# A change to a kernel

A Trainium2 kernel in raw Bass. Each change is traced through the code before it is run; then its result is given, and at the end why.

## The inputs

From the reference program:

~~~python
kernel_name = 'mk_prb_d1_jaxref_r8_8f3465'
~~~

The reference program's inputs, by name, type and shape:

~~~text
L0_attn_x: float32 [4, 512, 128]
L0_attn_g1: float32 [128]
L0_attn_b1: float32 [128]
L0_attn_Wqkv_a: float32 [128, 384]
L0_attn_bqkv_a: float32 [384]
L0_attn_Wp_a: float32 [128, 128]
L0_attn_bp_a: float32 [128]
L0_attn_Wqkv_s: float32 [128, 384]
L0_attn_bqkv_s: float32 [384]
L0_attn_Wo_s: float32 [128, 128]
L0_attn_bo_s: float32 [128]
L0_attn_Wo: float32 [128, 128]
L0_attn_bo: float32 [128]
L0_attn_gm: float32 [128]
L0_attn_bm: float32 [128]
L0_attn_W1: float32 [128, 512]
L0_attn_b1m: float32 [512]
L0_attn_W2: float32 [512, 128]
L0_attn_b2m: float32 [128]
L0_ffn_weight: float32 [128, 128]
L0_ffn_bias: float32 [128]
~~~

## The kernel

This version passes the check below. Parts that the changes do not touch are left out, as marked.

~~~python
from contextlib import ExitStack
import concourse.bass as bass
from concourse import mybir
P = 128
H = 16
E = 8
C = 128
VW = 32
NPROD = 6
KROWS = NPROD * E
CROWS = 3
KPAD = 96
NEG = -1e30
LN_EPS = 1e-5
DEN_EPS = 1e-6
ELU_SHIFT = 1e-4
FP8_MAX = 448.0
AMAX_MIN = 1e-12
FP8_MIN_NORMAL = 2.0 ** -6
FP8_ROUND = 1.5 * 2.0 ** 20
EXPONENT_BITS = 0x7F800000
ALU = mybir.AluOpType
ACT = mybir.ActivationFunctionType
# ... lines 24 to 27 left out
AX_X = mybir.AxisListType.X
QA, KA, QS, KS = range(4)
def attention_block_kernel(nc, x, g1, b1, Wqkv_a, bqkv_a, Wp_a, bp_a, Wqkv_s, bqkv_s, Wo_s, bo_s,
                           Wo, bo, gm, bm, W1, b1m, W2, b2m, ffn_w, ffn_b, out):
    B, L, D = x.shape
    N = L // C
    F = W1.shape[1]
    FC = F // P
    SCALE = float(E) ** -0.5
    assert D == P and H * E == D and B % 2 == 0
    RUNS = [(0, 3), (3, 2), (5, 1)]
    QUERIES = (QA, QS)
    SOFT = [(0, 0, 8), (0, 8, 8)] + [(m, 4 * g, 4) for m in range(1, N) for g in range(4)]
    NT = len(SOFT)
    LAST_TILE = {m: max(i for i, t in enumerate(SOFT) if t[0] == m) for m in range(N)}
    PREP_LINEAR = ["xTa", "xTb", f"p{KS}", f"p{QS}"]
    PREP_REST = [f"p{QA}", f"p{KA}", "vs", "kn"]
    LINEAR = ["l1nat", "l0T", "cTa", "l2nat", "l1T", "l3nat", "l2T", "l3T", "cTb"]
    MISC = {
# ... lines 47 to 51 left out
    SLOT = {stage: {name: i for i, name in enumerate(names)} for stage, names in MISC.items()}
    M_START, M_LOOP, M_END = len(MISC["start"]), len(MISC["loop"]), len(MISC["end"])
    M_ALL = M_START + (B - 1) * M_LOOP + M_END
    assert M_START % 2 == M_LOOP % 2 == M_END % 2 == 0
    PA = 4
    N_LIN = 2 * N
    SC_ORDER = [("lin", i) for i in range(PA)]
# ... lines 59 to 61 left out
    SC_SLOT = {use: i for i, use in enumerate(SC_ORDER)}
    NSC = len(SC_ORDER)
    assert NSC % 2 == 0
    N_ACC = 2 * N
    LAG = 3
    DVE_MASKS = (5, 8, 11)
    KEEP = 3e38
    with ExitStack() as ctx:
        def sb(name, shape, dt=F32):
            return ctx.enter_context(nc.sbuf_tensor(name, shape, dt))
        def sem(name):
            return ctx.enter_context(nc.semaphore(name))
# ... lines 74 to 94 left out
        xn_all = sb("xn_all", [P, B, N, P])
        xh_all = sb("xh_all", [P, B, N, P])
# ... lines 97 to 100 left out
        mv = sb("mv", [P, B * N, 2])
        var = sb("var", [P, B * N])
        sd = sb("sd", [P, B * N])
        rs = sb("rs", [P, B * N])
# ... lines 105 to 116 left out
        parts = [sb(f"parts{i}", [P, 3, L], BF16) for i in range(4)]
        rest = sb("rest", [P, 4, L])
# ... lines 119 to 134 left out
        oT = sb("oT", [P, 2, L])
        x1_all = xh_all
        c_rest = rest[0:H, 0, :]
        wp = pa_all[:, 2, 0:2 * P].rearrange("p (a d) -> p a d", a=2)
        wpT = pa_all[:, 2, 2 * P:4 * P].rearrange("p (a d) -> p a d", a=2)
# ... lines 140 to 148 left out
        o_sb = k_lin
        q_e = rest
        sc = [ctx.enter_context(nc.psum_tensor(f"sc{i}", [P, 1024], F32)) for i in range(2)]
        acc = [ctx.enter_context(nc.psum_tensor(f"acc{i}", [P, 512], F32)) for i in range(2)]
        misc = [ctx.enter_context(nc.psum_tensor(f"misc{i}", [P, 512], F32)) for i in range(2)]
# ... lines 154 to 162 left out
        sd_ready = sem("sd_ready")
        shift_ready = sem("shift_ready")
        xh_ready = sem("xh_ready")
        bias_ready = sem("bias_ready")
        pre_ready = sem("pre_ready")
        pre_full = sem("pre_full")
        amax_ready = sem("amax_ready")
        quantised = sem("quantised")
        xh_loaded = sem("xh_loaded")
        misc_full = sem("misc_full")
        sc_full = sem("sc_full")
        acc_full = sem("acc_full")
        c_ready = sem("c_ready")
        c_copied = sem("c_copied")
        xh_rest_ready = sem("xh_rest_ready")
        rs_ready = sem("rs_ready")
        xn_rest_ready = sem("xn_rest_ready")
        min_ready = sem("min_ready")
        exp_ready = sem("exp_ready")
        phi_ready = sem("phi_ready")
        state_ready = sem("state_ready")
        pa_used = sem("pa_used")
        tiles_taken = sem("tiles_taken")
        loads_begun = sem("loads_begun")
        lin_masked = sem("lin_masked")
        masked = sem("masked")
        dve_masked = sem("dve_masked")
# ... lines 190 to 195 left out
        misc_drained = [sem("misc_drained0"), sem("misc_drained1")]
        sc_drained = [sem("sc_drained0"), sem("sc_drained1")]
        acc_drained = [sem("acc_drained0"), sem("acc_drained1")]
        parts_ready = [sem(f"parts_ready{i}") for i in range(4)]
        scratch_written = [sem(f"scratch_written{i}") for i in range(4)]
        stacked = [sem(f"stacked{i}") for i in range(4)]
        scratch = [nc.dram_tensor(f"scratch{i}", (3, E, H, L), BF16, kind="Internal").ap() for i in range(4)]
# ... lines 203 to 207 left out
        early = [
            (w_cols[:, KS, :], Wqkv_s[:, P:2 * P]), (w_cols[:, QS, :], Wqkv_s[:, 0:P]),
            (w_nat[:, P:2 * P], Wqkv_s[:, 2 * P:3 * P]), (w_nat[:, 2 * P:3 * P], Wqkv_s[:, P:2 * P]),
            (w_cols[:, QA, :], Wqkv_a[:, 0:P]), (w_cols[:, KA, :], Wqkv_a[:, P:2 * P]),
            (w_nat[:, 0:P], Wqkv_a[:, 2 * P:3 * P]),
            (b_nat[:, P:2 * P], bqkv_s[2 * P:3 * P].partition_broadcast(P)),
# ... lines 214 to 224 left out
        EARLY_ALL = 16 * (len(early) + len(early_cols))
        LATE_ALL = 16 * (len(late) + len(late_cols))
        PRE_FULL = 4
        SC_MLP = 1 + B * (NSC // 2) + 2
        CONST_EARLY = 5
        CONST_ALL = 11
        class Use:
            def __init__(self, stage, b, name):
# ... lines 233 to 235 left out
                self.bank = misc[slot % 2]
                self.drained = misc_drained[slot % 2]
                if stage == "loop":
                    self.count_full = b * M_LOOP + (before + slot + 1)
                    self.count_open = b * (M_LOOP // 2) + (before // 2 + slot // 2)
                else:
                    self.count_full = before + slot + 1
                    self.count_open = before // 2 + slot // 2
                self.count_drained = self.count_open + 1
        def wait_misc_full(eng, it, name):
            eng.wait_ge(misc_full, Use(*it, name).count_full)
        def wait_misc_drained(eng, it, name):
            use = Use(*it, name)
            eng.wait_ge(use.drained, use.count_drained)
        def sc_of(use):
            return sc[SC_SLOT[use] % 2]
        def wait_sc_full(eng, b, use):
            eng.wait_ge(sc_full, b * NSC + SC_SLOT[use] + 1)
        def wait_sc_drained(eng, b, use):
            u = SC_SLOT[use]
            eng.wait_ge(sc_drained[u % 2], b * (NSC // 2) + u // 2 + 2)
        def unit(u):
            return f"{'ls'[u // N]}{u % N}"
        def apart(eng):
            eng.wait_ge(const_ready, 1)
        block = ctx.enter_context(nc.Block())
        @block.sync
        def _(sp):
            sp.dma_start(xn_all[:, 0, :, :], x_dram[0]).then_inc(x_loaded[0], 16)
            for dst, src in early:
                sp.dma_start(dst, src).then_inc(early_loaded, 16)
            for b in range(1, B):
                sp.dma_start(xn_all[:, b, :, :], x_dram[b]).then_inc(x_loaded[b], 16)
            for dst, src in late:
                sp.dma_start(dst, src).then_inc(late_loaded, 16)
            for dst, src in late_cols:
                sp.dma_start(dst, src.rearrange("(k p) -> p k", p=P), allow_slow_non_contiguous=True)\
                  .then_inc(late_loaded, 16)
            def load_tokens(b):
                sp.wait_ge(xh_rest_ready, 1)
                sp.wait_ge(xh_ready, 2)
                sp.dma_start(xh[:, :, :], xh_all[:, b, :, :]).then_inc(xh_loaded, 16)
            def write_parts(i, b, first=False):
                apart(sp)
                sp.wait_ge(parts_ready[i], b + 1)
                if b is not 0:
                    sp.sem_inc(loads_begun, 1)
                    sp.wait_ge(stacked[i], 16 * len(RUNS) * b)
                for part in range(3):
                    sp.dma_start(scratch[i][part].rearrange("e h t -> h e t"), parts[i][:, part, :])\
                      .then_inc(scratch_written[i], 16)
            def load_stack(i, b):
                apart(sp)
                sp.wait_ge(scratch_written[i], 16 * 3 * (b + 1))
                for run, (g, n) in enumerate(RUNS):
                    if i in QUERIES:
                        src = scratch[i][run:run + 1].rearrange("a e h t -> a e (h t)").to_broadcast([n, E, H * L])
                    else:
                        src = scratch[i][0:n].rearrange("a e h t -> (a e) (h t)")
                    sp.dma_start(stack[i][g * E:(g + n) * E, :, :].rearrange("r h t -> r (h t)"), src)\
                      .then_inc(stacked[i], 16)
            def load_maxima(b, half):
                apart(sp)
                sp.wait_ge(c_ready, 2 * b + half + 1)
                tokens = slice(half * L // 2, (half + 1) * L // 2)
                for r in range(CROWS):
                    sp.dma_start(stack[QA][KPAD + r:KPAD + r + 1, :, tokens], c_parts[:, r, tokens])\
                      .then_inc(c_stacked[half], 16)
            sp.wait_ge(stacks_cleared, 4)
            for pair in ((KS, QS), (QA, KA)):
                for i in pair:
                    write_parts(i, 0, first=True)
# ... lines 308 to 310 left out
            with sp.Fori(0, B - 1) as b:
                load_tokens(b + 1)
                for i in (QA, KA):
                    load_stack(i, b)
                load_maxima(b, 0)
                write_parts(KS, b + 1)
                load_maxima(b, 1)
                write_parts(QS, b + 1)
                apart(sp)
                wait_sc_full(sp, b, ("lin", N_LIN - 1))
                sp.sem_inc(loads_begun, 1)
# ... lines 322 to 346 left out
        def _(pool):
# ... lines 348 to 353 left out
            for tile, value in small:
                pool.memset(tile[tuple(slice(None) for _ in tile.shape)], value).then_inc(const_set, 1)
            for i, word in ((KS, 0), (QS, 0), (QA, 0), (KA, 0x3F803F80)):
                pool.memset(stack[i][:, :, :].rearrange("p h t -> p (h t)").bitcast(U32), word)\
                    .then_inc(stacks_cleared, 1)
# ... lines 359 to 372 left out
                .then_inc(const_ready, 1)
            pool.affine_select(out=mask_win[:, :, 1, :], in_=mask_win[:, :, 1, :], pattern=[[0, 2], [-1, C]],
                               compare_op=ALU.is_ge, fill=NEG, base=0, channel_multiplier=1)\
                .then_inc(const_ready, 1)
            pool.affine_select(out=mask_first[:, :, :], in_=mask_first[:, :, :], pattern=[[0, 4], [-1, C]],
                               compare_op=ALU.is_ge, fill=NEG, base=0, channel_multiplier=1)\
                .then_inc(const_ready, 1)
            pool.affine_select(out=window[:, 0, :], in_=window[:, 0, :], pattern=[[-1, C]],
                               compare_op=ALU.is_gt, fill=0.0, base=0, channel_multiplier=1).then_inc(const_ready, 1)
            pool.affine_select(out=window[:, 1, :], in_=window[:, 1, :], pattern=[[1, C]],
                               compare_op=ALU.is_ge, fill=0.0, base=0, channel_multiplier=-1)\
                .then_inc(const_ready, 1)
            pool.wait_ge(rs_ready, 1)
            for t in range(2 * N, B * N):
                x_t = xn_all[:, t // N, t % N, :]
                ins = pool.tensor_scalar(x_t, x_t, mv[:, t, 0:1], rs[:, t:t + 1], ALU.subtract, ALU.mult)
            ins.then_inc(xn_rest_ready, 1)
            pool.wait_ge(late_loaded, LATE_ALL)
            pool.tensor_tensor(b_out[:, :], b_out2[:, 0, :], b_out2[:, 1, :], ALU.add).then_inc(const_ready, 1)
            def masks(b, by_dve):
                for t in range(N_LIN):
                    wait_sc_drained(pool, b, ("lin", t))
                    pool.sem_inc(tiles_taken, 1)
                    p = pa[t % PA].rearrange("p (h r) -> p h r", r=C)
                    pool.affine_select(out=p, in_=p, pattern=[[0, 8], [1, C]], compare_op=ALU.is_ge,
                                       fill=0.0, base=0, channel_multiplier=-1).then_inc(lin_masked, 1)
                for i, (m, h0, nh) in enumerate(SOFT):
                    if i in by_dve:
                        continue
                    wait_sc_drained(pool, b, ("exp", i))
                    pool.sem_inc(tiles_taken, 1)
                    k = (N_LIN + i) % PA
                    if m == 0:
                        p = pa[k].rearrange("p (h r) -> p h r", r=C)
                        pool.affine_select(out=p, in_=p, pattern=[[0, nh], [1, C]], compare_op=ALU.is_ge,
                                           fill=0.0, base=0, channel_multiplier=-1).then_inc(masked, 1)
                    else:
                        p = pa[k].rearrange("p (h w r) -> p h w r", w=2, r=C)
                        pool.affine_select(out=p[:, :, 0, :], in_=p[:, :, 0, :], pattern=[[0, nh], [-1, C]],
                                           compare_op=ALU.is_gt, fill=0.0, base=0, channel_multiplier=1)
                        pool.affine_select(out=p[:, :, 1, :], in_=p[:, :, 1, :], pattern=[[0, nh], [1, C]],
                                           compare_op=ALU.is_ge, fill=0.0, base=0, channel_multiplier=-1)\
                            .then_inc(masked, 1)
            with pool.Fori(0, B - 1) as b:
                masks(b, DVE_MASKS)
            masks(B - 1, ())
            with pool.Fori(0, B) as b:
                pool.wait_ge(x_again, 16 * (b + 1))
                pool.tensor_tensor(r3.rearrange("p (n d) -> p n d", d=P), r3.rearrange("p (n d) -> p n d", d=P),
                                   b_out[:, :].rearrange("p (a d) -> p a d", a=1).to_broadcast([P, N, P]),
                                   ALU.add).then_inc(resid_ready, 1)
                pool.wait_ge(resid_ready, b + 1)
                pool.wait_ge(sc_drained[1], SC_MLP + b + 1)
                pool.tensor_tensor(o_sb[:, :], r2, r3, ALU.add).then_inc(out_ready, 1)
        @block.scalar
        def _(act):
            for dst, src in early_cols:
                act.dma_start(dst, src.rearrange("(k p) -> p k", p=P), allow_slow_non_contiguous=True)\
                   .then_inc(early_loaded, 16)
            def root(j, first, last):
                tokens = slice(first * N, last * N)
                act.wait_ge(var_ready, j)
                nc.scalar.activation(sd[:, tokens], var[:, tokens], ACT.Sqrt).then_inc(sd_ready, 1)
            def second_norm(j, first, last):
                act.wait_ge(shift_ready, j)
                for b in range(first, last):
                    for n in range(N):
                        t = b * N + n
                        dst = xh_all[:, b, n, :] if b else xh[:, n, :]
                        ins = nc.scalar.activation(dst, xn_all[:, b, n, :], ACT.Identity,
                                                   scale=rs[:, t:t + 1], bias=shift[:, t:t + 1])
                    ins.then_inc(xh_ready, 1)
            def drain(it, name, dst, src, func=ACT.Copy, **kw):
                use = Use(*it, name)
                act.wait_ge(misc_full, use.count_full)
                nc.scalar.activation(dst, use.bank[src], func, **kw).then_inc(use.drained, 1)
            def turned(it, k):
                half = L // 2
                drain(it, ("xTa", "xTb")[k], xT[:, k * half:(k + 1) * half], (slice(None), slice(0, half)),
                      ACT.Identity, scale=cols[:, 4:5], bias=cols[:, 5:6])
            def project(it, b, i):
                if it[0] != "start":
                    act.wait_ge(parts_ready[i], b)
                drain(it, f"p{i}", f[:, i, :], (slice(None), slice(None)), ACT.Identity,
                      scale=SCALE if i in (QA, QS) else 1.0, bias=gb[:, i:i + 1])
            def exp_min(b, c):
                j = (1, 0, 2)[c]
                act.wait_ge(min_ready, 3 * b + c + 1)
                nc.scalar.activation(phi[:, j, :], phi[:, j, :], ACT.Exp).then_inc(exp_ready, 1)
            def copy_lin(b, t):
                wait_sc_full(act, b, ("lin", t))
                if t >= PA:
                    act.wait_ge(acc_full, b * N + (t - PA) // 2 + 1)
                nc.scalar.activation(pa[t % PA], sc_of(("lin", t))[:, :], ACT.Copy)\
                    .then_inc(sc_drained[SC_SLOT["lin", t] % 2], 1)
            def save_acc(it, b, u):
                if u < N:
                    act.wait_ge(acc_full, b * N + u + 1)
                else:
                    act.wait_ge(pa_used, b * NT + LAST_TILE[u - N] + 1)
                if u >= 2:
                    wait_misc_full(act, it, unit(u - 2) + "nat")
                nc.scalar.activation(acc_s[u % 2][:, :], acc[u % 2][:, :], ACT.Copy)\
                    .then_inc(acc_drained[u % 2], 1)
            def save_T(it, u):
                kind, n = u // N, u % N
                drain(it, unit(u) + "T", oT[:, kind, n * C:(n + 1) * C], (slice(None), slice(0, C)))
            def copy_maxima(it, half):
                use = Use(*it, ("cTa", "cTb")[half])
                act.wait_ge(misc_full, use.count_full)
                sem_done = c_copied if it[0] == "end" and half else use.drained
                nc.scalar.activation(c_f[:, half * L // 2:(half + 1) * L // 2], use.bank[0:H, 0:L // 2], ACT.Copy)\
                    .then_inc(sem_done, 1)
            def attend(it, b):
                more = it[0] == "loop"
                for t in range(PA):
                    copy_lin(b, t)
                    if more and t in (1, 3):
                        turned(it, t // 2)
                copy_lin(b, 4)
                if more:
                    project(it, b + 1, KS)
                copy_lin(b, 5)
                save_acc(it, b, 0)
                if more:
                    exp_min(b + 1, 0)
                copy_lin(b, 6)
                save_acc(it, b, 1)
                copy_lin(b, 7)
                save_acc(it, b, 2)
                if more:
                    project(it, b + 1, QS)
                save_acc(it, b, 3)
                save_T(it, 0)
                copy_maxima(it, 0)
                for n in range(1, N):
                    save_T(it, n)
                copy_maxima(it, 1)
                for i in range(NT + 8):
                    if more and i in (1, 5):
                        exp_min(b + 1, 1 + i // 5)
                    if i < NT:
                        wait_sc_full(act, b, ("exp", i))
                        if i < PA:
                            act.wait_ge(acc_full, b * N + (N_LIN - PA + i) // 2 + 1)
                        else:
                            act.wait_ge(pa_used, b * NT + i - PA + 1)
                        nc.scalar.activation(pa[(N_LIN + i) % PA], sc_of(("exp", i))[:, :], ACT.Exp)\
                            .then_inc(sc_drained[SC_SLOT["exp", i] % 2], 1)
                    if more and i in (0, 1):
                        project(it, b + 1, (QA, KA)[i])
                    for m in range(N):
                        if i == LAST_TILE[m] + LAG + 1:
                            save_acc(it, b, N + m)
                        if i == LAST_TILE[m] + LAG + 5:
                            save_T(it, N + m)
                    if not more and i == LAST_TILE[N - 1] + LAG + 2:
                        root(5, 0, B - 1)
            root(1, 0, 1)
            root(2, 0, 1)
            second_norm(1, 0, 1)
            act.wait_ge(early_loaded, EARLY_ALL)
            act.wait_ge(bias_ready, 2)
            start = ("start", 0)
            turned(start, 0)
            turned(start, 1)
            project(start, 0, KS)
            project(start, 0, QS)
            root(3, 1, B)
            project(start, 0, QA)
            project(start, 0, KA)
            for c in range(2):
                exp_min(0, c)
            act.wait_ge(pre_full, 2)
            for k in range(2):
                nc.scalar.activation(wpT[:, k, :], sc[k][:, 0:P], ACT.Copy).then_inc(sc_drained[k], 1)
            exp_min(0, 2)
            act.wait_ge(pre_full, 4)
            for k in range(2):
                nc.scalar.activation(w_mix[:, k, :], acc[k][:, 0:P], ACT.Copy).then_inc(acc_drained[k], 1)
            root(4, 1, B)
            second_norm(2, 1, 2)
            with act.Fori(0, B - 1) as b:
                attend(("loop", b), b)
            attend(("end", B - 1), B - 1)
            root(6, B - 1, B)
            def turned_quantised(t):
                act.wait_ge(pre_full, PRE_FULL + t + 1)
                width = P if t == 1 else L
                first = max(t - 1, 0) * L
                dst = wqT[:, :] if t == 1 else xqT_all[:, first:first + L]
                nc.scalar.activation(dst, sc[t % 2][:, 0:width // 2].bitcast(BF16), ACT.Copy)\
                    .then_inc(sc_drained[t % 2], 1)
            def gelus(b):
                act.wait_ge(sc_full, NSC * B + b)
                for k in range(FC):
                    act.wait_ge(misc_full, M_ALL + 6 * b + 2 + k)
                    nc.scalar.activation(hid[:, k, :], misc[(1 + k) % 2][:, :], ACT.Gelu, bias=b1c[:, k:k + 1])\
                        .then_inc(misc_drained[(1 + k) % 2], 1)
            for t in range(B):
                turned_quantised(t)
            with act.Fori(0, B - 1) as b:
                gelus(b)
            turned_quantised(B)
            gelus(B - 1)
        @block.vector
        def _(dve):
            done = [0]
            base = [0]
            def step(ins):
                done[0] += 1
                ins.then_inc(dve_step, 1)
                dve.wait_ge(dve_step, base[0] + done[0])
            def rsqrt(tokens, j):
                nc.vector.tensor_scalar(var[:, tokens], mv[:, tokens, 1], LN_EPS, None, ALU.add).then_inc(var_ready, 1)
                rsqrt_end(tokens, j)
            def rsqrt_end(tokens, j):
                ve, root, r, t = var[:, tokens], sd[:, tokens], rs[:, tokens], rt[:, tokens]
                dve.wait_ge(sd_ready, j)
                step(nc.vector.reciprocal(r, root))
                step(nc.vector.tensor_tensor(t, r, r, ALU.mult))
                step(nc.vector.tensor_tensor(t, t, ve, ALU.mult))
                step(nc.vector.tensor_scalar(t, t, -0.5, 1.5, ALU.mult, ALU.add))
                step(nc.vector.tensor_tensor(r, r, t, ALU.mult))
            def norm(j, k, first, last):
                tokens = slice(first * N, last * N)
                for t in range(first * N, last * N):
                    if k == 0 and t % N == 0:
                        dve.wait_ge(x_loaded[t // N], 16)
                    if k == 1 and t == 2 * N:
                        dve.wait_ge(xn_rest_ready, 1)
                    ins = nc.vector.bn_stats(st_all[:, t // N, t % N, :], xn_all[:, t // N, t % N, :])
                step(ins)
                for t in range(first * N, last * N):
                    ins = nc.vector.bn_aggr(mv[:, t, :], st_all[:, t // N, t % N, :])
                step(ins)
                rsqrt(tokens, j)
                if k == 0:
                    if last == B:
                        dve.sem_inc(rs_ready, 1)
                    for t in range(first * N, min(last, 2) * N):
                        x_t = xn_all[:, t // N, t % N, :]
                        ins = nc.vector.tensor_scalar(x_t, x_t, mv[:, t, 0:1], rs[:, t:t + 1],
                                                      ALU.subtract, ALU.mult)
                    step(ins)
                else:
                    nc.vector.scalar_tensor_tensor(out=shift[:, tokens], in0=mv[:, tokens, 0], scalar=-1.0,
                                                   in1=rs[:, tokens], op0=ALU.mult, op1=ALU.mult)\
                        .then_inc(shift_ready, 1)
            def add_rows(it, name, v, o):
                use = Use(*it, name)
                dve.wait_ge(misc_full, use.count_full)
                row = b_nat[:, o:o + P].rearrange("p (h e) -> p h e", e=E)
                for n in range(N):
                    ins = nc.vector.tensor_tensor(v[:, n, :, 0:E],
                                                  use.bank[:, n * C:(n + 1) * C].rearrange("p (h e) -> p h e", e=E),
                                                  row, ALU.add)
                ins.then_inc(use.drained, 1)
            def split(i, src):
                step(nc.vector.tensor_copy(parts[i][:, 0, :], src))
                step(nc.vector.tensor_tensor(rest[:, i, :], src, parts[i][:, 0, :], ALU.subtract))
                step(nc.vector.tensor_copy(parts[i][:, 1, :], rest[:, i, :]))
                nc.vector.tensor_tensor(parts[i][:, 2, :], rest[:, i, :], parts[i][:, 1, :], ALU.subtract)\
                    .then_inc(parts_ready[i], 1)
            def elu_begin(it, c):
                if c < 2:
                    wait_misc_drained(dve, it, f"p{(KS, QS)[c]}")
                src = (f[:, KS, :], f[:, QS, :], k_lin[:, :])[c]
                nc.vector.tensor_scalar(phi[:, (1, 0, 2)[c], :], src, 0.0, None, ALU.min).then_inc(min_ready, 1)
                step(nc.vector.tensor_scalar(src, src, 0.0, ELU_SHIFT, ALU.max, ALU.add))
            def elu_end(b, c):
                src, dst = (f[:, KS, :], f[:, QS, :], k_lin[:, :])[c], phi[:, (1, 0, 2)[c], :]
                dve.wait_ge(exp_ready, 3 * b + c + 1)
                nc.vector.tensor_tensor(dst, dst, src, ALU.add).then_inc(phi_ready, 1)
            def split_linear(b, c):
                dve.wait_ge(phi_ready, 3 * b + c + 1)
                split((KS, QS)[c], phi[:, (1, 0)[c], :])
            def prepare_values(it):
                add_rows(it, "vs", v_s, P)
                use = Use(*it, "kn")
                dve.wait_ge(misc_full, use.count_full)
                nc.vector.tensor_tensor(k_lin[:, :].rearrange("p (n d) -> p n d", d=P),
                                        use.bank[:, :].rearrange("p (n d) -> p n d", d=P),
                                        b_nat[:, 2 * P:3 * P].rearrange("p (a d) -> p a d", a=1)
                                        .to_broadcast([P, N, P]), ALU.add).then_inc(use.drained, 1)
                dve.wait_ge(use.drained, use.count_drained)
                elu_begin(it, 2)
            def mask_window(b, i):
                wait_sc_drained(dve, b, ("exp", i))
                p = pa[(N_LIN + i) % PA].rearrange("p (h k) -> p h k", k=2 * C)
                nc.vector.tensor_tensor(p, p, window[:, :, :].rearrange("p (a w) r -> p a (w r)", a=1)
                                        .to_broadcast([P, 4, 2 * C]), ALU.min).then_inc(dve_masked, 1)
            def prepare_window(it, i):
                wait_misc_drained(dve, it, f"p{i}")
                split(i, f[:, i, :])
            def add_state(it, b, n):
                use = Use(*it, "kv12" if n else "kv0")
                dve.wait_ge(misc_full, use.count_full)
                o = 2 * P * (n // 2)
                m = use.bank[:, o:o + H * (E + 1)].rearrange("p (h f) -> p h f", h=H)
                if n == 0:
                    nc.vector.tensor_tensor(state[0][:, :, 0:E + 1], m, own_head[:, :, :], ALU.mult)\
                        .then_inc(use.drained, 1)
                else:
                    if n > 1:
                        dve.wait_ge(state_ready, 2 * b + n - 1)
                        nc.vector.tensor_tensor(kv_new[:, :, :], m, own_head[:, :, :], ALU.mult)\
                            .then_inc(use.drained, 1)
                        dve.wait_ge(use.drained, use.count_drained)
                    else:
                        step(nc.vector.tensor_tensor(kv_new[:, :, :], m, own_head[:, :, :], ALU.mult))
                        wait_misc_drained(dve, it, "kv0")
                    nc.vector.tensor_tensor(state[n][:, :, 0:E + 1], state[n - 1][:, :, 0:E + 1],
                                            kv_new[:, :, :], ALU.add).then_inc(state_ready, 1)
            def split_maxima(it, half):
                tokens = slice(half * L // 2, (half + 1) * L // 2)
                if it[0] == "end" and half:
                    dve.wait_ge(c_copied, 1)
                else:
                    wait_misc_drained(dve, it, ("cTa", "cTb")[half])
                step(nc.vector.tensor_copy(c_parts[:, 0, tokens], c_f[:, tokens]))
                step(nc.vector.tensor_tensor(c_rest[:, tokens], c_f[:, tokens], c_parts[:, 0, tokens], ALU.subtract))
                step(nc.vector.tensor_copy(c_parts[:, 1, tokens], c_rest[:, tokens]))
                nc.vector.tensor_tensor(c_parts[:, 2, tokens], c_rest[:, tokens], c_parts[:, 1, tokens],
                                        ALU.subtract).then_inc(c_ready, 1)
            def top(b, i):
                m, h0, nh = SOFT[i]
                wait_sc_full(dve, b, ("max", i))
                nc.vector.tensor_reduce(negc[:, m, h0:h0 + nh],
                                        sc_of(("max", i))[:, :].rearrange("p (h s) -> p h s", h=nh),
                                        AX_X, ALU.max, negate=True).then_inc(sc_drained[SC_SLOT["max", i] % 2], 1)
            def normalise(it, u):
                kind = u // N
                use = Use(*it, unit(u) + "nat")
                dve.wait_ge(misc_full, use.count_full)
                m = use.bank[:, :].rearrange("p (h f) -> p h f", f=VW)
                if kind == 0:
                    step(nc.vector.tensor_scalar(den[:, :], m[:, :, E], DEN_EPS, None, ALU.add))
                step(nc.vector.reciprocal(rden[:, :], m[:, :, E] if kind else den[:, :]))
                if u >= 2:
                    wait_misc_full(dve, it, unit(u - 2) + "T")
                nc.vector.tensor_tensor(nat[u % 2][:, :].rearrange("p (h e) -> p h e", e=E), m[:, :, 0:E],
                                        rden[:, :].rearrange("p (h a) -> p h a", a=1).to_broadcast([P, H, E]),
                                        ALU.mult).then_inc(use.drained, 1)
            rows = []
            def token_stats(first, last):
                for t in range(first, last):
                    ins = nc.vector.bn_stats(st_all[:, t // N, t % N, :], x1_all[:, t // N, t % N, :])
                step(ins)
                for t in range(first, last):
                    ins = nc.vector.bn_aggr(mv[:, t, :], st_all[:, t // N, t % N, :])
                step(ins)
            def norm_tokens(b):
                for n in range(N):
                    ins = nc.vector.tensor_scalar(hn[:, n, :], x1_all[:, b, n, :], mv[:, b * N + n, 0:1],
                                                  rs[:, bass.ds(b * N + n, 1)], ALU.subtract, ALU.mult)
                ins.then_inc(h_ready, 1)
            y, big = q_e[:, QS, :], q_e[:, KS, :]
            def quantise(k, dst, src, scale, w):
                if k:
                    dve.wait_ge(quantised, k)
                step(nc.vector.tensor_scalar(y[:, 0:w], src, scale, None, ALU.mult))
                step(nc.vector.tensor_scalar(big[:, 0:w].bitcast(I32), y[:, 0:w].bitcast(I32),
                                             EXPONENT_BITS, None, ALU.bitwise_and))
                step(nc.vector.tensor_scalar(big[:, 0:w], big[:, 0:w], FP8_MIN_NORMAL, FP8_ROUND,
                                             ALU.max, ALU.mult))
                step(nc.vector.tensor_tensor(y[:, 0:w], y[:, 0:w], big[:, 0:w], ALU.add))
                nc.vector.tensor_tensor(dst, y[:, 0:w], big[:, 0:w], ALU.subtract).then_inc(quantised, 1)
            def attend(it, b):
                more = it[0] == "loop"
                after = {4: 0, 6: 1, 9: 2, 12: 3}
                for i in range(NT):
                    top(b, i)
                    if i == 9:
                        split_maxima(it, 0)
                    if i in after:
                        normalise(it, after[i])
                    if not more and i == 3:
                        nc.vector.tensor_reduce(am[:, 0:1], xn_all[:, :, :, :].rearrange("p b n d -> p (b n d)"),
                                                AX_X, ALU.max, apply_absolute_value=True)
                        nc.vector.tensor_reduce(am[:, 1:2], wf[:, :], AX_X, ALU.max, apply_absolute_value=True)\
                            .then_inc(amax_ready, 1)
                    if more:
                        if i == 0:
                            elu_begin(it, 0)
                        if i == 2:
                            elu_end(b + 1, 0)
                            split_linear(b + 1, 0)
                split_maxima(it, 1)
                if more:
# ... lines 763 to 767 left out
                    mask_window(b, 5)
                    normalise(it, N)
                    prepare_window(it, QA)
                    mask_window(b, 8)
                    normalise(it, N + 1)
                    mask_window(b, 11)
                    prepare_window(it, KA)
                    normalise(it, N + 2)
                    add_rows(it, "va", v_a, 0)
                    normalise(it, N + 3)
                    for n in range(N - 1):
                        add_state(it, b + 1, n)
                else:
                    use = Use(*it, "cTb")
                    dve.wait_ge(misc_full, use.count_full)
                    nc.vector.tensor_reduce(am1[:, :], use.bank[0:1, 2 * P:4 * P].rearrange("p (a d) -> p a d", a=2),
                                            AX_X, ALU.max).then_inc(use.drained, 1)
                    dve.wait_ge(use.drained, use.count_drained)
                    nc.vector.tensor_scalar(am1[:, :], am1[:, :], AMAX_MIN, None, ALU.max).then_inc(amax_ready, 1)
                    normalise(it, N)
                    use = Use(*it, "amb")
                    dve.wait_ge(misc_full, use.count_full)
                    nc.vector.tensor_copy(amb[:, :], use.bank[:, 0:2]).then_inc(use.drained, 1)
                    dve.wait_ge(use.drained, use.count_drained)
                    step(nc.vector.reciprocal(amb[:, :], amb[:, :]))
                    step(nc.vector.tensor_scalar(fscale[:, :], amb[:, :], FP8_MAX, None, ALU.mult))
                    step(nc.vector.reciprocal(finv[:, :], fscale[:, :]))
                    step(nc.vector.tensor_tensor(dequant[:, :], finv[:, 0:1], finv[:, 1:2], ALU.mult))
                    rows[:] = [xn_all[:, t, :, :].rearrange("p n d -> p (n d)") for t in range(B)]
                    quantise(0, xq[:, 0, :], rows[0], fscale[:, 0:1], L)
                    normalise(it, N + 1)
                    quantise(1, wq[:, :], wf[:, :], fscale[:, 1:2], P)
                    quantise(2, xq[:, 1, :], rows[1], fscale[:, 0:1], L)
                    normalise(it, N + 2)
                    quantise(3, xq[:, 2, :], rows[2], fscale[:, 0:1], L)
                    token_stats(0, (B - 1) * N)
                    normalise(it, N + 3)
                    rsqrt(slice(0, (B - 1) * N), 5)
                    norm_tokens(0)
                use = Use(*it, "mix")
                dve.wait_ge(misc_full, use.count_full)
                step(nc.vector.tensor_tensor(x1_all[:, b, :, :], use.bank[:, :].rearrange("p (n d) -> p n d", d=P),
                                             xn_all[:, b, :, :], ALU.add))
                nc.vector.tensor_tensor(x1_all[:, b, :, :], x1_all[:, b, :, :],
                                        b_mix[:, :].rearrange("p (a d) -> p a d", a=1).to_broadcast([P, N, P]),
                                        ALU.add).then_inc(use.drained, 1)
            norm(1, 0, 0, 1)
            norm(2, 1, 0, 1)
            dve.wait_ge(early_loaded, EARLY_ALL)
            nc.vector.tensor_scalar(gb[:, :], cols[:, 0:4], 1.0, None, ALU.mult).then_inc(bias_ready, 1)
            dve.wait_ge(bias_ready, 1)
            nc.vector.tensor_scalar(gb[:, 0:4:2], cols[:, 0:4:2], SCALE, None, ALU.mult).then_inc(bias_ready, 1)
            norm(3, 0, 1, B)
            start = ("start", 0)
            elu_begin(start, 0)
            elu_begin(start, 1)
            dve.wait_ge(const_ready, CONST_EARLY)
            for c in range(2):
                elu_end(0, c)
                split_linear(0, c)
            prepare_values(start)
            elu_end(0, 2)
            dve.wait_ge(late_loaded, LATE_ALL)
            step(nc.vector.tensor_scalar(pre_col[:, :], cols[:, 8:9], cols[:, 9:10], None, ALU.add))
            nc.vector.tensor_scalar(pre, ones[:, :], pre_col[:, :], None, ALU.mult).then_inc(pre_ready, 1)
            prepare_window(start, QA)
            prepare_window(start, KA)
            add_rows(start, "va", v_a, 0)
            for n in range(N - 1):
                add_state(start, 0, n)
            use = Use(*start, "pre")
            dve.wait_ge(misc_full, use.count_full)
            nc.vector.tensor_tensor(b_mix[:, :], use.bank[:, 0:P], bo_rows, ALU.add).then_inc(use.drained, 1)
            norm(4, 1, 1, B)
            dve.wait_ge(shift_ready, 2)
            for t in range(2 * N, B * N):
                ins = nc.vector.tensor_scalar(xh_all[:, t // N, t % N, :], xn_all[:, t // N, t % N, :],
                                              mv[:, t, 0:1], rs[:, t:t + 1], ALU.subtract, ALU.mult)
            ins.then_inc(xh_rest_ready, 1)
            before = done[0]
            LOOP_STEPS = 6 + 3 + 12 + 1 + 3 * N + 1
            done[0] = 0
            with dve.Fori(0, B - 1) as b:
                base[0] = b * LOOP_STEPS + before
                attend(("loop", b), b)
            assert done[0] == LOOP_STEPS
            base[0] = 0
            done[0] = before + (B - 1) * LOOP_STEPS
            attend(("end", B - 1), B - 1)
            def norm_columns(bank, count):
                dve.wait_ge(misc_full, count)
                nc.vector.tensor_scalar(hT[:, :], misc[bank][:, :], cols[:, 6:7], cols[:, 7:8], ALU.mult, ALU.add)\
                    .then_inc(misc_drained[bank], 1)
            def sums(b, bank, full, drained):
                dve.wait_ge(sc_drained[1], SC_MLP + b)
                dve.wait_ge(misc_full, full)
                nc.vector.scalar_tensor_tensor(out=r1, in0=misc[bank][:, :], scalar=dequant[:, 0:1],
                                               in1=x1_all[:, b, :, :].rearrange("p n d -> p (n d)"),
                                               op0=ALU.mult, op1=ALU.add).then_inc(misc_drained[bank], 1)
                dve.wait_ge(misc_drained[bank], drained)
                dve.wait_ge(resid_ready, b + 1)
                dve.wait_ge(sc_full, NSC * B + b + 1)
                nc.vector.tensor_tensor(r2, sc[1][:, 0:512], r1, ALU.add).then_inc(sc_drained[1], 1)
            wait_misc_drained(dve, ("end", B - 1), "mix")
            token_stats((B - 1) * N, B * N)
            last_tokens = slice((B - 1) * N, B * N)
            nc.vector.tensor_scalar(var[:, last_tokens], mv[:, last_tokens, 1], LN_EPS, None, ALU.add)\
                .then_inc(var_ready, 1)
            norm_columns(0, M_ALL + 1)
            rsqrt_end(last_tokens, 6)
            quantise(4, xq[:, 3, :], rows[3], fscale[:, 0:1], L)
            with dve.Fori(0, B - 1) as b:
                norm_tokens(b + 1)
                norm_columns(1, M_ALL + 6 * b + 6)
                sums(b, 0, M_ALL + 6 * b + 7, b * 3 + M_ALL // 2 + 4)
            sums(B - 1, 1, M_ALL + 6 * B, 3 * B + M_ALL // 2)
        @block.tensor
        def _(pe):
            def open_misc(it, name):
                use = Use(*it, name)
                if it[0] != "start" or use.count_open > 0:
                    pe.wait_ge(use.drained, use.count_open)
                return use.bank
            def open_sc(b, use):
                u = SC_SLOT[use]
                pe.wait_ge(sc_drained[u % 2], b * (NSC // 2) + u // 2 + 1)
                return sc[u % 2]
            def open_acc(b, u):
                pe.wait_ge(acc_drained[u % 2], b * (N_ACC // 2) + u // 2 + 1)
                return acc[u % 2]
            def turn(it, b, k):
                if k == 0:
                    if it[0] == "start":
                        pe.wait_ge(xh_ready, 1)
                    else:
                        pe.wait_ge(xh_loaded, 16 * b)
                m = open_misc(it, ("xTa", "xTb")[k])
                for n in range(N // 2):
                    ins = nc.tensor.transpose(m[:, n * C:(n + 1) * C], xh[:, k * N // 2 + n, :], ident[:, :])
                ins.then_inc(misc_full, 1)
            def project(it, i):
                m = open_misc(it, f"p{i}")
                nc.tensor.matmul(m[:, :], w_cols[:, i, :], xT[:, :], start=True, stop=True).then_inc(misc_full, 1)
            def natural(it, name, o):
                m = open_misc(it, name)
                for n in range(N):
                    ins = nc.tensor.matmul(m[:, n * C:(n + 1) * C], xT[:, n * C:(n + 1) * C], w_nat[:, o:o + P],
                                           start=True, stop=True)
                ins.then_inc(misc_full, 1)
            def key_values(it, b, n):
                if n == 0:
                    pe.wait_ge(phi_ready, 3 * (b + 1))
                m = open_misc(it, "kv12" if n else "kv0")
                for c in range(n, 2 * n + 1):
                    o = 2 * P * (c // 2)
                    ins = nc.tensor.matmul(m[:, o:o + H * (E + 1)], phi[:, 2, c * C:(c + 1) * C],
                                           v_s[:, c, :, 0:E + 1], start=True, stop=True)
                ins.then_inc(misc_full, 1)
            def lin_scores(b, t):
                dst = open_sc(b, ("lin", t))
                n, h0 = t // 2, 8 * (t % 2)
                for hh in range(8):
                    ins = nc.tensor.matmul(dst[:, hh * C:(hh + 1) * C],
                                           stack[KS][0:KPAD, h0 + hh, n * C:(n + 1) * C],
                                           stack[QS][0:KPAD, h0 + hh, n * C:(n + 1) * C], start=True, stop=True)
                ins.then_inc(sc_full, 1)
# ... lines 934 to 948 left out
            def exp_scores(b, i):
                mc, h0, nh = SOFT[i]
                t = open_sc(b, ("exp", i))
                half = 8 // nh
                for hh in range(nh):
                    for w in range(half):
                        key = (mc - half + 1 + w) * C
                        o = (hh * half + w) * C
                        ins = nc.tensor.matmul(t[:, o:o + C], stack[KA][0:KPAD + CROWS, h0 + hh, key:key + C],
                                               stack[QA][0:KPAD + CROWS, h0 + hh, mc * C:(mc + 1) * C],
                                               start=True, stop=True)
                ins.then_inc(sc_full, 1)
# ... lines 961 to 998 left out
            def to_tokens(it, b, u):
                m = open_misc(it, unit(u) + "nat")
                pe.wait_ge(acc_drained[u % 2], b * (N_ACC // 2) + u // 2 + 2)
                for g in range(4):
                    ins = nc.tensor.transpose(m[:, g * C:(g + 1) * C], acc_s[u % 2][:, g * C:(g + 1) * C],
                                              ident[:, :])
                ins.then_inc(misc_full, 1)
            def to_columns(it, u):
                m = open_misc(it, unit(u) + "T")
                wait_misc_drained(pe, it, unit(u) + "nat")
                nc.tensor.transpose(m[:, 0:C], nat[u % 2][:, :], ident[:, :]).then_inc(misc_full, 1)
# ... lines 1010 to 1117 left out
            def turn_tokens(b, bank, opened):
                pe.wait_ge(h_ready, b + 1)
                pe.wait_ge(misc_drained[bank], opened)
                for n in range(N):
                    ins = nc.tensor.transpose(misc[bank][:, n * C:(n + 1) * C], hn[:, n, :], ident[:, :])
                ins.then_inc(misc_full, 1)
            def turn_quantised(t):
                pe.wait_ge(quantised, t + 1)
                pe.wait_ge(sc_drained[t % 2], 1 + B * (NSC // 2) + t // 2)
                turned = sc[t % 2][:, 0:256].bitcast(BF16)
                if t == 1:
                    ins = nc.tensor.transpose(turned[:, 0:P], wq[:, :], ident16[:, :])
                else:
                    for n in range(N):
                        ins = nc.tensor.transpose(turned[:, n * C:(n + 1) * C],
                                                  xq[:, max(t - 1, 0), n * C:(n + 1) * C], ident16[:, :])
                ins.then_inc(pre_full, 1)
# ... lines 1135 to 1167 left out
_INS = ["x", "g1", "b1", "Wqkv_a", "bqkv_a", "Wp_a", "bp_a", "Wqkv_s", "bqkv_s", "Wo_s", "bo_s", "Wo", "bo",
        "gm", "bm", "W1", "b1m", "W2", "b2m"]
_INS = ["L0_attn_" + n for n in _INS] + ["L0_ffn_weight", "L0_ffn_bias"]
def kernel(**inputs):
# ... lines 1172 to 1176 left out
    for name in _INS:
        a = _np.ascontiguousarray(inputs[name])
        arrays[name] = a
        args.append(nc.dram_tensor(name, a.shape, F32, kind="ExternalInput").ap())
    shape = arrays["L0_attn_x"].shape
    args.append(nc.dram_tensor("out", shape, F32, kind="ExternalOutput").ap())
# ... lines 1183 to 1186 left out
~~~

## The check

Each version is built for the chip and then run in the instruction-level simulator with its race detector on. The run must end, and the outputs must be finite and agree with the reference within bounds. A version can fail by a data race, a semaphore race, a deadlock, NaN or inf, wrong values, a read of memory that it has not written, or a refusal by the build. The simulator fills memory that was never written with NaN and refuses most reads of bytes that still belong to an earlier tile.

## Change 1, to the kernel above

~~~diff
--- before.py
+++ after.py
@@ -174,7 +174,8 @@
         acc_full = sem("acc_full")
         c_ready = sem("c_ready")
         c_copied = sem("c_copied")
-        xh_rest_ready = sem("xh_rest_ready")
+        part_copied = sem("part_copied")
+        rest_ready = sem("rest_ready")
         rs_ready = sem("rs_ready")
         xn_rest_ready = sem("xn_rest_ready")
         min_ready = sem("min_ready")
@@ -272,8 +273,8 @@
                 sp.dma_start(dst, src.rearrange("(k p) -> p k", p=P), allow_slow_non_contiguous=True)\
                   .then_inc(late_loaded, 16)
             def load_tokens(b):
-                sp.wait_ge(xh_rest_ready, 1)
-                sp.wait_ge(xh_ready, 2)
+                apart(sp)
+                sp.wait_ge(xh_ready, b + 1)
                 sp.dma_start(xh[:, :, :], xh_all[:, b, :, :]).then_inc(xh_loaded, 16)
             def write_parts(i, b, first=False):
                 apart(sp)
@@ -382,6 +383,13 @@
             pool.affine_select(out=window[:, 1, :], in_=window[:, 1, :], pattern=[[1, C]],
                                compare_op=ALU.is_ge, fill=0.0, base=0, channel_multiplier=-1)\
                 .then_inc(const_ready, 1)
+            for k, i in enumerate((QA, KA)):
+                pool.wait_ge(part_copied, k + 1)
+                pool.tensor_tensor(rest[:, i, :], f[:, i, :], parts[i][:, 0, :], ALU.subtract).then_inc(rest_ready, 1)
+            for k, i in enumerate((QA, KA)):
+                pool.wait_ge(part_copied, k + 3)
+                pool.tensor_tensor(parts[i][:, 2, :], rest[:, i, :], parts[i][:, 1, :], ALU.subtract)\
+                    .then_inc(parts_ready[i], 1)
             pool.wait_ge(rs_ready, 1)
             for t in range(2 * N, B * N):
                 x_t = xn_all[:, t // N, t % N, :]
@@ -413,6 +421,13 @@
                         pool.affine_select(out=p[:, :, 1, :], in_=p[:, :, 1, :], pattern=[[0, nh], [1, C]],
                                            compare_op=ALU.is_ge, fill=0.0, base=0, channel_multiplier=-1)\
                             .then_inc(masked, 1)
+            pool.wait_ge(shift_ready, 3)
+            pool.wait_ge(xh_ready, 2)
+            for b in range(2, B):
+                for t in range(b * N, (b + 1) * N):
+                    ins = pool.tensor_scalar(xh_all[:, b, t % N, :], xn_all[:, b, t % N, :],
+                                             mv[:, t, 0:1], rs[:, t:t + 1], ALU.subtract, ALU.mult)
+                ins.then_inc(xh_ready, 1)
             with pool.Fori(0, B - 1) as b:
                 masks(b, DVE_MASKS)
             masks(B - 1, ())
@@ -527,7 +542,7 @@
                         if i == LAST_TILE[m] + LAG + 5:
                             save_T(it, N + m)
                     if not more and i == LAST_TILE[N - 1] + LAG + 2:
-                        root(5, 0, B - 1)
+                        root(6, 0, B - 1)
             root(1, 0, 1)
             root(2, 0, 1)
             second_norm(1, 0, 1)
@@ -536,13 +551,18 @@
             start = ("start", 0)
             turned(start, 0)
             turned(start, 1)
+            root(3, 1, B)
             project(start, 0, KS)
             project(start, 0, QS)
-            root(3, 1, B)
             project(start, 0, QA)
             project(start, 0, KA)
+            for i in (QA, KA):
+                nc.scalar.activation(parts[i][:, 0, :], f[:, i, :], ACT.Copy).then_inc(part_copied, 1)
             for c in range(2):
                 exp_min(0, c)
+            for k, i in enumerate((QA, KA)):
+                act.wait_ge(rest_ready, k + 1)
+                nc.scalar.activation(parts[i][:, 1, :], rest[:, i, :], ACT.Copy).then_inc(part_copied, 1)
             act.wait_ge(pre_full, 2)
             for k in range(2):
                 nc.scalar.activation(wpT[:, k, :], sc[k][:, 0:P], ACT.Copy).then_inc(sc_drained[k], 1)
@@ -550,12 +570,13 @@
             act.wait_ge(pre_full, 4)
             for k in range(2):
                 nc.scalar.activation(w_mix[:, k, :], acc[k][:, 0:P], ACT.Copy).then_inc(acc_drained[k], 1)
-            root(4, 1, B)
+            root(4, 1, 2)
             second_norm(2, 1, 2)
+            root(5, 2, B)
             with act.Fori(0, B - 1) as b:
                 attend(("loop", b), b)
             attend(("end", B - 1), B - 1)
-            root(6, B - 1, B)
+            root(7, B - 1, B)
             def turned_quantised(t):
                 act.wait_ge(pre_full, PRE_FULL + t + 1)
                 width = P if t == 1 else L
@@ -743,10 +764,10 @@
                 after = {4: 0, 6: 1, 9: 2, 12: 3}
                 for i in range(NT):
                     top(b, i)
+                    if i in after:
+                        normalise(it, after[i])
                     if i == 9:
                         split_maxima(it, 0)
-                    if i in after:
-                        normalise(it, after[i])
                     if not more and i == 3:
                         nc.vector.tensor_reduce(am[:, 0:1], xn_all[:, :, :, :].rearrange("p b n d -> p (b n d)"),
                                                 AX_X, ALU.max, apply_absolute_value=True)
@@ -802,7 +823,7 @@
                     quantise(3, xq[:, 2, :], rows[2], fscale[:, 0:1], L)
                     token_stats(0, (B - 1) * N)
                     normalise(it, N + 3)
-                    rsqrt(slice(0, (B - 1) * N), 5)
+                    rsqrt(slice(0, (B - 1) * N), 6)
                     norm_tokens(0)
                 use = Use(*it, "mix")
                 dve.wait_ge(misc_full, use.count_full)
@@ -830,20 +851,14 @@
             dve.wait_ge(late_loaded, LATE_ALL)
             step(nc.vector.tensor_scalar(pre_col[:, :], cols[:, 8:9], cols[:, 9:10], None, ALU.add))
             nc.vector.tensor_scalar(pre, ones[:, :], pre_col[:, :], None, ALU.mult).then_inc(pre_ready, 1)
-            prepare_window(start, QA)
-            prepare_window(start, KA)
             add_rows(start, "va", v_a, 0)
             for n in range(N - 1):
                 add_state(start, 0, n)
             use = Use(*start, "pre")
             dve.wait_ge(misc_full, use.count_full)
             nc.vector.tensor_tensor(b_mix[:, :], use.bank[:, 0:P], bo_rows, ALU.add).then_inc(use.drained, 1)
-            norm(4, 1, 1, B)
-            dve.wait_ge(shift_ready, 2)
-            for t in range(2 * N, B * N):
-                ins = nc.vector.tensor_scalar(xh_all[:, t // N, t % N, :], xn_all[:, t // N, t % N, :],
-                                              mv[:, t, 0:1], rs[:, t:t + 1], ALU.subtract, ALU.mult)
-            ins.then_inc(xh_rest_ready, 1)
+            norm(4, 1, 1, 2)
+            norm(5, 1, 2, B)
             before = done[0]
             LOOP_STEPS = 6 + 3 + 12 + 1 + 3 * N + 1
             done[0] = 0
@@ -874,7 +889,7 @@
             nc.vector.tensor_scalar(var[:, last_tokens], mv[:, last_tokens, 1], LN_EPS, None, ALU.add)\
                 .then_inc(var_ready, 1)
             norm_columns(0, M_ALL + 1)
-            rsqrt_end(last_tokens, 6)
+            rsqrt_end(last_tokens, 7)
             quantise(4, xq[:, 3, :], rows[3], fscale[:, 0:1], L)
             with dve.Fori(0, B - 1) as b:
                 norm_tokens(b + 1)
~~~

### Trace

1. The hunks in order.
 - Semaphores: `xh_rest_ready` goes; `part_copied` and `rest_ready` come.
 - `load_tokens`: waits `const_ready`, then `xh_ready >= b + 1`.
 - Pool, early: subtractions write `rest[:, QA/KA]` and `parts[QA/KA][:, 2]`, incrementing `rest_ready` and `parts_ready`.
 - Pool, before `masks`: writes `xh_all[:, b]` for b from 2, incrementing `xh_ready`.
 - Scalar: `root` calls are renumbered and moved; four copies write `parts[i][:, 0]` and `parts[i][:, 1]`.
 - Vector: `normalise` moves ahead of `split_maxima` at i == 9; two `prepare_window(start, ...)` calls go; `norm(4, 1, 1, B)` becomes `norm(4, 1, 1, 2)` and `norm(5, 1, 2, B)`; the `xh_all` loop goes; root indices 5 and 6 become 6 and 7.

2. Do the root numbers match? `rsqrt` increments `var_ready` once per call. Norms 1, 2, 3, 4, 5 give 1 to 5, the end phase's `rsqrt(slice(0, (B - 1) * N), 6)` gives 6, and the last explicit increment gives 7. Scalar runs root(1), root(2), root(3, 1, B), root(4, 1, 2), root(5, 2, B), root(6, 0, B-1), root(7). Token ranges agree pairwise. Root 3 now precedes the projections: it needs only `var_ready` 3, and the Vector engine reaches `norm(3, 0, 1, B)` before `elu_begin`, without any projection. No cycle.

3. Token counts, with B = 4 from `xq[:, 3, :]` and `rows[3]`. `xh_ready` becomes 1 and 2 from Scalar's `second_norm`. Pool does `pool.wait_ge(xh_ready, 2)` and then gives 3 for b = 2 and 4 for b = 3. `load_tokens(1)` waits 2, `load_tokens(2)` waits 3, `load_tokens(3)` waits 4. Pool cannot increment before 2 is reached, so no wait can be met by the wrong increment.

4. Are Pool's inputs for `xh_all` ready? It reads `xn_all`, `mv` and `rs` for t >= 2N. `pool.wait_ge(shift_ready, 3)` needs norms 2, 4 and 5. Norm 5 waits `xn_rest_ready` at `t == 2 * N`, which Pool's own earlier normalisation raises, so Pool's write of `xn_all` is ordered before its new read through that round trip. Norm 4 covers only t in N..2N, whose `rs` Pool's first normalisation does not read; norm 5 overwrites `mv` and `rs` after `xn_rest_ready`. Ordered.

5. Could Pool block the others? Pool waits `part_copied` 1 and 2 before `rs_ready`. Scalar raises them after `project(start, 0, KA)`. Waits 3 and 4 need `exp_min(0, 0)` and `exp_min(0, 1)`, fed by `elu_begin`, which follows norm 3 on Vector. The five `const_ready` increments that `CONST_EARLY` names come before Pool's new block. Then `shift_ready` 3 comes after Pool's `xn_rest_ready` and its `const_ready` for `b_out`. No cycle shows in these lines.

6. The removed `prepare_window(start, QA)` did more than compute: `wait_misc_drained(dve, it, f"p{i}")` made the reader of `f[:, i, :]` wait for Scalar's drain that wrote it. The replacement is on Scalar:
 `project(start, 0, QA)`, `project(start, 0, KA)`, then
 `nc.scalar.activation(parts[i][:, 0, :], f[:, i, :], ACT.Copy)`.
 `project` ends in `nc.scalar.activation(dst, use.bank[src], func, **kw).then_inc(use.drained, 1)` with dst `f[:, i, :]`. So Scalar reads what Scalar has just written. Which wait stands between?

7. By hand. Scalar waits `misc_full` for pQA and issues write f[QA]; it waits `misc_full` for pKA and issues write f[KA]; then it issues read f[QA] and read f[KA], with no `wait_ge` between the last write and the reads. Does the `misc_full` wait for pKA imply that f[QA] has landed? By `misc[slot % 2]`, pKA uses the other bank if it is the next slot, as the order of `PREP_REST` suggests; `open_misc` then waits only for the drain of that other bank. In any case f[KA] is drained by the immediately preceding projection and read two instructions later with no wait on its `drained`.

8. Does the engine order this itself? The Trainium skill's VectorE page measures that a pipeline drain does not make a same-engine read-after-write safe; it names a ScalarE accumulator output read stale by the next op's `scale` as well, and says that a semaphore removes it. The measurement is not of a full-tile Scalar copy, and one instruction lies between here. The engine's FIFO queue gives issue order, not completed writes.

9. How does the code elsewhere treat the same hazard? Vector's `step` waits on its own increment after every dependent op; `dve.wait_ge(bias_ready, 1)` separates two Vector writes of `gb`; Pool does `pool.wait_ge(resid_ready, b + 1)` on its own result. Scalar's other inputs come from another engine's semaphore: `exp_min` waits `min_ready`, the second copy waits `rest_ready`. The new first copies alone consume a Scalar result without a wait. Nothing printed orders the accesses to `f[:, KA, :]`.

10. The rest of the parts chain. Pool's `rest` waits `part_copied` k + 1, Scalar's second copy waits `rest_ready` k + 1, and Pool's last subtraction waits `part_copied` k + 3, which also covers Pool's own `rest` write through Scalar. Four in-order Scalar increments make the counts 1 to 4 unambiguous. `parts_ready[i]` is 1 from Pool; later Vector increments follow `act.wait_ge(parts_ready[i], b)` in `project`. `c_rest` shares `rest[:, QA]`, but its first write in the loop lies behind the stacked parts and the scores.

11. Reordering at i == 9: `normalise(it, 2)` waits for `l2nat`, and `cTa` is drained by Scalar's `copy_maxima`, not by `split_maxima`. `c_ready` merely comes later. The tensor engine's lines for `turn_maxima` are left out; no printed wait makes `l2nat` depend on `c_ready`. The step count stays at `LOOP_STEPS`, since the loop's operations are the same, and `before` is taken after the start phase.

12. Weighing. Counts, waits across engines and bounds hold. The one unclosed place is Scalar's copy of `f[:, i, :]` straight after Scalar's drains, with the old wait on `drained` gone. It occurs on every schedule and early in the run, so a race detector that follows completion should report it first. The residual doubt is whether the detector counts a same-engine pair on Scalar. Forecast: a data race on `f`.

Verdict before the run: it fails with a data race (chance of passing: 17 in 100).

### Result

The version failed with a data race.

~~~text
RaceCondition: Single-core race (core 0)
READ(f) without proper synchronization with prior op WRITE(f) which is Activation instruction #16, but this READ is only synchronized with Activation instructions through #15.
Prior Instruction I-559 : ACT Activation wait:S[misc_full]>=5 out=[dt.float32@f_set:[[2048, 128], [1, 512]]] in=[dt.float32@misc0_set:[[512, 128], [1, 512]], dt.float32@gb_set:[[4, 128], [1, 1]], 0.3535533905932738, 0] func=ActivationFunctionType.Identity  update:S[misc_drained0]++1
Current Instruction I-562 : ACT Activation out=[dt.bfloat16@parts0_set:[[1536, 128], [1, 512]]] in=[dt.float32@f_set:[[2048, 128], [1, 512]], 0, 1, 0] func=ActivationFunctionType.Copy  update:S[part_copied]++1
~~~

## Trying a fix

Step 7 found this fault. I-559 is the `pQA` drain (`misc_full` 5, Activation #16), and I-562 copies `f[:, QA, :]` while ordered only through #15. The `KA` copy has the same gap. Each copy can be given a wait for its own projection's `drained` count, as the removed `prepare_window` had.

~~~diff
--- before.py
+++ after.py
@@ -558,4 +558,5 @@
             project(start, 0, KA)
             for i in (QA, KA):
+                wait_misc_drained(act, start, f"p{i}")
                 nc.scalar.activation(parts[i][:, 0, :], f[:, i, :], ACT.Copy).then_inc(part_copied, 1)
             for c in range(2):
~~~

Each copy now waits for the completed write it reads, and Pool's reads of `f` inherit that order through `part_copied`. Both waits name increments that Scalar has already issued, so they add no cycle, and no semaphore count changes. The main remaining risk is a second fault hidden by this early one, such as Pool's later `xh_all` writes or the reordered `normalise`; the printed waits appear to cover both. Chance of passing: 85 in 100.

The patched version passed the check.

The run confirms that waiting for each projection's `drained` count closes the race; the patched version was not run on a chip. This is a cure. Pool's `xh_all` writes and the earlier `normalise` stayed in and passed with it. No part of the change is given up, only the chance for each copy to start before the drain it reads has completed. No run tested either wait alone.

## Why change 1 failed

The rule that the message applies is that a read must be ordered behind the completion of the write that it reads, even when one engine issues both; the order may come from a direct wait or an explicit drain, or through another engine. Before the change the read stood on Vector behind `wait_misc_drained(dve, it, f"p{i}")`.

For a chip it is unclear: the Trainium skill's VectorE page measures stale reads for back-to-back Vector instructions and for a ScalarE accumulator output, and on Vector one intervening op removed them. Here one Activation intervenes, so those measurements do not decide this Scalar pair, and no run shown was on a chip.

The trace in hindsight. The forecast was right, by the true cause. Steps 6 and 7 decided it. Step 7 reasoned about `misc_full` from the order of `PREP_REST`, since the `MISC` table is left out; the message's count and bank agree with it. Step 9 ended on KA, while the message names QA, which step 7 had left as a question. The first result settles the doubt in step 12: the detector does count a same-engine pair on Scalar. The patched version keeps the order that step 11 judged and passed, so that order raises no fault in the check. No second fault showed.

To carry over. When a read moves onto the engine that produced the data, list the wait that the old reader performed and check that the new reader is ordered, directly or through another engine, behind the completion of the write; here the wait for another bank's matmul did not stand in for that.
